# Moving the SiLU and output-gate products of the mixing stage from GpSimd to the Vector engine, two fused instructions per tile

A Trainium2 kernel in raw Bass, reviewed for correctness before it was run.

## The reference

~~~python
import numpy as np
import jax
import jax.numpy as jnp
def _softmax(x, axis=-1):
    return jax.nn.softmax(x, axis=axis)
def _gelu(x):
    return jax.nn.gelu(x, approximate=True)
def _silu(x):
    return jax.nn.silu(x)
def _sigmoid(x):
    return jax.nn.sigmoid(x)
def _layernorm(x, axis=-1, eps=1e-05):
    m = jnp.mean(x, axis=axis, keepdims=True)
    v = jnp.var(x, axis=axis, keepdims=True)
    return (x - m) / jnp.sqrt(v + eps)
def _scatter_add(tgt, idx, src, axis=0):
    return tgt.at[idx].add(src)
def _segment_sum(src, seg, n):
    return jax.ops.segment_sum(src, seg, n)
kernel_name = 'mk_recurrent_d1_jaxref_r8_ce7b84'
def setup_inputs(seed: int=0):
    np.random.seed(seed)
    _w = jnp.asarray
    def _L0_attn_setup():
        import jax, jax.numpy as jnp
        import numpy as np
        from jax.scipy.linalg import expm
        EPS = 1e-05
        def _layernorm(x, g, b):
            m = x.mean(-1, keepdims=True)
            v = ((x - m) ** 2).mean(-1, keepdims=True)
            return (x - m) / jnp.sqrt(v + EPS) * g + b
        H, S, K = (128, 64, 3)
        B, T = (4, 512)
        key = jax.random.key(seed)
        ks = jax.random.split(key, 12)
        sc = 0.02
        inp = {'x': jax.random.normal(ks[0], (B, T, H), jnp.float32), 'A': -jnp.abs(jax.random.normal(ks[1], (S, S), jnp.float32) * sc), 'dt_A': jnp.asarray(0.1, jnp.float32), 'B_w': jax.random.normal(ks[2], (S, H), jnp.float32) * sc, 'B_b': jnp.zeros((S,), jnp.float32), 'C_w': jax.random.normal(ks[3], (S, H), jnp.float32) * sc, 'C_b': jnp.zeros((S,), jnp.float32), 'D_w': jax.random.normal(ks[4], (H, S), jnp.float32) * sc, 'D_b': jnp.zeros((H,), jnp.float32), 'conv_w': jax.random.normal(ks[5], (H, 1, K), jnp.float32) * sc, 'conv_b': jnp.zeros((H,), jnp.float32), 'gate_w': jax.random.normal(ks[6], (2 * H, H), jnp.float32) * sc, 'gate_b': jnp.zeros((2 * H,), jnp.float32), 'ln_in_g': jnp.ones((H,), jnp.float32), 'ln_in_b': jnp.zeros((H,), jnp.float32), 'ln_st_g': jnp.ones((S,), jnp.float32), 'ln_st_b': jnp.zeros((S,), jnp.float32)}
        return inp
    _L0_attn_in = _L0_attn_setup()
    def _L0_ffn_setup():
        import jax, jax.numpy as jnp
        import numpy as np
        from jax.scipy.linalg import expm
        B, S, D, E, K, NROT = (2, 256, 128, 8, 2, 3)
        EPS = 1e-05
        def _gelu(x):
            return jax.nn.gelu(x, approximate=False)
        def _forward(x, ln_gamma, ln_beta, abel_w, abel_b, moe_gate_w, moe_gate_b, ew1, eb1, ew2, eb2, gens, gc_w, gc_b):
            residual = x
            mu = jnp.mean(x, axis=-1, keepdims=True)
            var = jnp.mean((x - mu) ** 2, axis=-1, keepdims=True)
            xn = (x - mu) * jax.lax.rsqrt(var + EPS) * ln_gamma + ln_beta
            abel_out = _gelu(xn @ abel_w + abel_b)
            logits = xn @ moe_gate_w + moe_gate_b
            topw, topi = jax.lax.top_k(logits, K)
            topw = jax.nn.softmax(topw, axis=-1)
            w_dense = jnp.sum(jax.nn.one_hot(topi, E, dtype=xn.dtype) * topw[..., None], axis=-2)
            h = _gelu(jnp.einsum('bsd,edh->ebsh', xn, ew1) + eb1[:, None, None, :])
            eo = jnp.einsum('ebsh,ehd->ebsd', h, ew2) + eb2[:, None, None, :]
            moe_out = jnp.einsum('ebsd,bse->bsd', eo, w_dense)
            for i in range(NROT):
                moe_out = moe_out @ expm(gens[i])
            combined = jnp.concatenate([abel_out, moe_out], axis=-1)
            gate = jax.nn.sigmoid(combined @ gc_w + gc_b)
            mixed = abel_out * (1.0 - gate) + moe_out * gate
            return residual + mixed
        key = jax.random.key(seed)
        ks = jax.random.split(key, 16)
        sc = 0.02
        x = jax.random.normal(ks[0], (B, S, D), jnp.float32)
        ln_gamma = 1.0 + sc * jax.random.normal(ks[1], (D,), jnp.float32)
        ln_beta = sc * jax.random.normal(ks[2], (D,), jnp.float32)
        abel_w = sc * jax.random.normal(ks[3], (D, D), jnp.float32)
        abel_b = sc * jax.random.normal(ks[4], (D,), jnp.float32)
        moe_gate_w = sc * jax.random.normal(ks[5], (D, E), jnp.float32)
        moe_gate_b = sc * jax.random.normal(ks[6], (E,), jnp.float32)
        ew1 = sc * jax.random.normal(ks[7], (E, D, 2 * D), jnp.float32)
        eb1 = sc * jax.random.normal(ks[8], (E, 2 * D), jnp.float32)
        ew2 = sc * jax.random.normal(ks[9], (E, 2 * D, D), jnp.float32)
        eb2 = sc * jax.random.normal(ks[10], (E, D), jnp.float32)
        g = sc * jax.random.normal(ks[11], (NROT, D, D), jnp.float32)
        gens = 0.5 * (g - jnp.swapaxes(g, -1, -2))
        gc_w = sc * jax.random.normal(ks[12], (2 * D, 1), jnp.float32)
        gc_b = sc * jax.random.normal(ks[13], (1,), jnp.float32)
        return dict(x=x, ln_gamma=ln_gamma, ln_beta=ln_beta, abel_w=abel_w, abel_b=abel_b, moe_gate_w=moe_gate_w, moe_gate_b=moe_gate_b, ew1=ew1, eb1=eb1, ew2=ew2, eb2=eb2, gens=gens, gc_w=gc_w, gc_b=gc_b)
    _L0_ffn_in = _L0_ffn_setup()
    _d = {'L0_attn_x': _L0_attn_in['x'], 'L0_attn_A': _L0_attn_in['A'], 'L0_attn_dt_A': _L0_attn_in['dt_A'], 'L0_attn_B_w': _L0_attn_in['B_w'], 'L0_attn_B_b': _L0_attn_in['B_b'], 'L0_attn_C_w': _L0_attn_in['C_w'], 'L0_attn_C_b': _L0_attn_in['C_b'], 'L0_attn_D_w': _L0_attn_in['D_w'], 'L0_attn_D_b': _L0_attn_in['D_b'], 'L0_attn_conv_w': _L0_attn_in['conv_w'], 'L0_attn_conv_b': _L0_attn_in['conv_b'], 'L0_attn_gate_w': _L0_attn_in['gate_w'], 'L0_attn_gate_b': _L0_attn_in['gate_b'], 'L0_attn_ln_in_g': _L0_attn_in['ln_in_g'], 'L0_attn_ln_in_b': _L0_attn_in['ln_in_b'], 'L0_attn_ln_st_g': _L0_attn_in['ln_st_g'], 'L0_attn_ln_st_b': _L0_attn_in['ln_st_b'], 'L0_ffn_ln_gamma': _L0_ffn_in['ln_gamma'], 'L0_ffn_ln_beta': _L0_ffn_in['ln_beta'], 'L0_ffn_abel_w': _L0_ffn_in['abel_w'], 'L0_ffn_abel_b': _L0_ffn_in['abel_b'], 'L0_ffn_moe_gate_w': _L0_ffn_in['moe_gate_w'], 'L0_ffn_moe_gate_b': _L0_ffn_in['moe_gate_b'], 'L0_ffn_ew1': _L0_ffn_in['ew1'], 'L0_ffn_eb1': _L0_ffn_in['eb1'], 'L0_ffn_ew2': _L0_ffn_in['ew2'], 'L0_ffn_eb2': _L0_ffn_in['eb2'], 'L0_ffn_gens': _L0_ffn_in['gens'], 'L0_ffn_gc_w': _L0_ffn_in['gc_w'], 'L0_ffn_gc_b': _L0_ffn_in['gc_b']}
    _x0 = _d['L0_attn_x']
    _d['L0_attn_x'] = jax.random.normal(jax.random.fold_in(jax.random.key(seed), 1), (8, 512, 128), dtype=_x0.dtype)
    del _x0
    return _d
def reference(L0_attn_x, L0_attn_A, L0_attn_dt_A, L0_attn_B_w, L0_attn_B_b, L0_attn_C_w, L0_attn_C_b, L0_attn_D_w, L0_attn_D_b, L0_attn_conv_w, L0_attn_conv_b, L0_attn_gate_w, L0_attn_gate_b, L0_attn_ln_in_g, L0_attn_ln_in_b, L0_attn_ln_st_g, L0_attn_ln_st_b, L0_ffn_ln_gamma, L0_ffn_ln_beta, L0_ffn_abel_w, L0_ffn_abel_b, L0_ffn_moe_gate_w, L0_ffn_moe_gate_b, L0_ffn_ew1, L0_ffn_eb1, L0_ffn_ew2, L0_ffn_eb2, L0_ffn_gens, L0_ffn_gc_w, L0_ffn_gc_b):
    def _L0_attn_ref(x, A, dt_A, B_w, B_b, C_w, C_b, D_w, D_b, conv_w, conv_b, gate_w, gate_b, ln_in_g, ln_in_b, ln_st_g, ln_st_b):
        import jax, jax.numpy as jnp
        import numpy as np
        from jax.scipy.linalg import expm
        EPS = 1e-05
        def _layernorm(x, g, b):
            m = x.mean(-1, keepdims=True)
            v = ((x - m) ** 2).mean(-1, keepdims=True)
            return (x - m) / jnp.sqrt(v + EPS) * g + b
        Bt, T, H = x.shape
        K = conv_w.shape[-1]
        pad = K // 2
        x_norm = _layernorm(x, ln_in_g, ln_in_b)
        xc = jnp.transpose(x_norm, (0, 2, 1))
        xc = jax.lax.conv_general_dilated(xc, conv_w, window_strides=(1,), padding=[(pad, pad)], dimension_numbers=('NCH', 'OIH', 'NCH'), feature_group_count=H)
        xc = xc + conv_b[None, :, None]
        x_norm = x_norm + jnp.transpose(xc, (0, 2, 1))
        gate_all = x_norm @ gate_w.T + gate_b
        gate, input_gate = (gate_all[..., :H], gate_all[..., H:])
        gate = jax.nn.sigmoid(gate)
        Bm = x_norm * jax.nn.sigmoid(input_gate) @ B_w.T + B_b
        Cm = x_norm @ C_w.T + C_b
        A_bar = expm(dt_A * A)
        def step(state, bc):
            b_t, c_t = bc
            s = state @ A_bar + b_t
            s = _layernorm(s, ln_st_g, ln_st_b)
            return (s, c_t * s)
        state0 = jnp.zeros((Bt, A.shape[0]), x.dtype)
        _, ys = jax.lax.scan(step, state0, (jnp.transpose(Bm, (1, 0, 2)), jnp.transpose(Cm, (1, 0, 2))))
        ssm = jnp.transpose(ys, (1, 0, 2))
        ssm = ssm @ D_w.T + D_b
        return ssm * gate
    def _L0_ffn_ref(x, ln_gamma, ln_beta, abel_w, abel_b, moe_gate_w, moe_gate_b, ew1, eb1, ew2, eb2, gens, gc_w, gc_b):
        import jax, jax.numpy as jnp
        import numpy as np
        from jax.scipy.linalg import expm
        B, S, D, E, K, NROT = (2, 256, 128, 8, 2, 3)
        EPS = 1e-05
        def _gelu(x):
            return jax.nn.gelu(x, approximate=False)
        def _forward(x, ln_gamma, ln_beta, abel_w, abel_b, moe_gate_w, moe_gate_b, ew1, eb1, ew2, eb2, gens, gc_w, gc_b):
            residual = x
            mu = jnp.mean(x, axis=-1, keepdims=True)
            var = jnp.mean((x - mu) ** 2, axis=-1, keepdims=True)
            xn = (x - mu) * jax.lax.rsqrt(var + EPS) * ln_gamma + ln_beta
            abel_out = _gelu(xn @ abel_w + abel_b)
            logits = xn @ moe_gate_w + moe_gate_b
            topw, topi = jax.lax.top_k(logits, K)
            topw = jax.nn.softmax(topw, axis=-1)
            w_dense = jnp.sum(jax.nn.one_hot(topi, E, dtype=xn.dtype) * topw[..., None], axis=-2)
            h = _gelu(jnp.einsum('bsd,edh->ebsh', xn, ew1) + eb1[:, None, None, :])
            eo = jnp.einsum('ebsh,ehd->ebsd', h, ew2) + eb2[:, None, None, :]
            moe_out = jnp.einsum('ebsd,bse->bsd', eo, w_dense)
            for i in range(NROT):
                moe_out = moe_out @ expm(gens[i])
            combined = jnp.concatenate([abel_out, moe_out], axis=-1)
            gate = jax.nn.sigmoid(combined @ gc_w + gc_b)
            mixed = abel_out * (1.0 - gate) + moe_out * gate
            return residual + mixed
        return _forward(x, ln_gamma, ln_beta, abel_w, abel_b, moe_gate_w, moe_gate_b, ew1, eb1, ew2, eb2, gens, gc_w, gc_b)
    x = L0_attn_x
    xn = _layernorm(x, axis=-1)
    s = _L0_attn_ref(xn, L0_attn_A, L0_attn_dt_A, L0_attn_B_w, L0_attn_B_b, L0_attn_C_w, L0_attn_C_b, L0_attn_D_w, L0_attn_D_b, L0_attn_conv_w, L0_attn_conv_b, L0_attn_gate_w, L0_attn_gate_b, L0_attn_ln_in_g, L0_attn_ln_in_b, L0_attn_ln_st_g, L0_attn_ln_st_b)
    g = _silu(_L0_ffn_ref(xn, L0_ffn_ln_gamma, L0_ffn_ln_beta, L0_ffn_abel_w, L0_ffn_abel_b, L0_ffn_moe_gate_w, L0_ffn_moe_gate_b, L0_ffn_ew1, L0_ffn_eb1, L0_ffn_ew2, L0_ffn_eb2, L0_ffn_gens, L0_ffn_gc_w, L0_ffn_gc_b))
    x = x + s * g
    return x
_drawn_inputs = setup_inputs
def setup_inputs(seed=0):
    import zlib
    import numpy as np
    out = dict(_drawn_inputs(seed))
    spreads = {'L0_attn_B_b': (0.0, 0.53),
     'L0_attn_C_b': (0.0, 0.676),
     'L0_attn_D_b': (0.0, 0.269),
     'L0_attn_conv_b': (0.0, 0.8),
     'L0_attn_gate_b': (0.0, 0.8),
     'L0_attn_ln_in_g': (1.0, 0.6),
     'L0_attn_ln_in_b': (0.0, 0.8),
     'L0_attn_ln_st_g': (1.0, 0.6),
     'L0_attn_ln_st_b': (0.0, 0.362)}
    factors = {'L0_attn_A': 8.0,
     'L0_attn_B_w': 8.0,
     'L0_attn_C_w': 3.028,
     'L0_attn_conv_w': 8.0,
     'L0_attn_gate_w': 8.0,
     'L0_ffn_ln_gamma': 8.0,
     'L0_ffn_ln_beta': 8.0,
     'L0_ffn_abel_w': 8.0,
     'L0_ffn_abel_b': 37.479,
     'L0_ffn_moe_gate_w': 8.0,
     'L0_ffn_moe_gate_b': 8.0,
     'L0_ffn_ew1': 8.0,
     'L0_ffn_eb1': 8.0,
     'L0_ffn_ew2': 8.0,
     'L0_ffn_eb2': 60.857,
     'L0_ffn_gens': 8.0,
     'L0_ffn_gc_w': 8.0}
    for name, (base, spread) in spreads.items():
        noise = np.random.default_rng([zlib.crc32(name.encode()), seed]).standard_normal(out[name].shape)
        drawn = base * np.exp(spread * noise) if base else spread * noise
        out[name] = jnp.asarray(drawn.astype(out[name].dtype))
    for name, factor in factors.items():
        out[name] = (out[name] * factor).astype(out[name].dtype)
    return out
~~~

## The kernel before

This version passed the check below.

Parts that the change does not touch are left out, as marked.

~~~python
from contextlib import ExitStack
import concourse.bass as bass
from concourse import mybir
ALU = mybir.AluOpType
ACT = mybir.ActivationFunctionType
AX_X = mybir.AxisListType.X
F32 = mybir.dt.float32
BF16 = mybir.dt.bfloat16
F32R = mybir.dt.float32r
P = 128
EPS = 1e-5
SCALE_STEPS = 5
TAYLOR = 10
UNROLL = 8
SEG = 16
ROUNDS = 5
MAGIC_ROUNDS = 2
TOLERANCE = 1e-5
ROOT_TOLERANCE = 4e-3
ds = bass.ds
ROOT_SCALE = 0.375 ** 0.5
ROOT_MAGIC = float(0x5F3759DF - 3051435)
ROOT_LINEAR = -1.25 / ROOT_SCALE
ROOT_CONST = 1.875
def build(nc, I, out):
    NB, T, H = I["L0_attn_x"].shape
    S = I["L0_attn_A"].shape[0]
    E, _, F = I["L0_ffn_ew1"].shape
    NROT = I["L0_ffn_gens"].shape[0]
    K = F // P
    SUB = T // P
    NS = NB * SUB
    L = T // SEG
    assert NB * SEG == P and L % UNROLL == 0 and S == 64
    assert H == P and T % P == 0 and F % P == 0 and NROT + 1 == 4 and SUB == 4 and E == 8
    with ExitStack() as ctx:
        sems = {}
        def sem(name):
            if name not in sems:
                sems[name] = ctx.enter_context(nc.semaphore(name))
            return sems[name]
        def sb(name, shape, dt=F32):
            return ctx.enter_context(nc.sbuf_tensor(name, shape, dt))
        banks = [ctx.enter_context(nc.psum_tensor(f"bank{i}", [P, 512], F32)) for i in range(8)]
# ... lines 45 to 106 left out
        X = sb("X", [P, NS, P])
# ... lines 108 to 118 left out
        CT = xaT[:, :, 0:2 * P].rearrange("p b (m n) -> p b m n", n=P)
# ... lines 120 to 126 left out
        XE, XT, EX, ET = (ex[:, i * 512:(i + 1) * 512].rearrange("p (m n) -> p m n", m=4) for i in range(4))
# ... lines 128 to 131 left out
        def buf(i):
            return fx[:, i * 512:(i + 1) * 512].rearrange("p (s h) -> p s h", s=SUB)
        abel, gate_t, silu_t, acc, diff, base, sc0, sc1 = (buf(i) for i in range(8))
        scaled = [sc0, sc1]
        dots = sb("dots", [P, 4, SUB])
        dot_a, dot_d, gc, gg = (dots[:, i] for i in range(4))
        zbuf = sb("zbuf", [P, 2, SUB, P])
        N_W = 19
# ... lines 140 to 157 left out
        with nc.Block() as front:
# ... lines 159 to 198 left out
            def _(pool):
                pool.memset(ident[:, :], 0.0).then_inc(sem("ident_zero"), 1)
                pool.wait_ge(sem("ident_zero"), 1)
                pool.affine_select(out=ident[:, :], in_=ident[:, :], compare_op=ALU.not_equal, fill=1.0, base=0,
                                   pattern=[[-1, P]], channel_multiplier=1).then_inc(sem("ident_ready"), 1)
                pool.memset(ones[:, :], 1.0).then_inc(sem("ones_ready"), 1)
# ... lines 205 to 208 left out
                pool.wait_ge(sem("shift_zero"), 1)
                pool.affine_select(out=shift[:, :], in_=shift[:, :], compare_op=ALU.not_equal, fill=1.0, base=1,
                                   pattern=[[-1, P]], channel_multiplier=1).then_inc(sem("shift_ones"), 1)
                pool.wait_ge(sem("shift_ones"), 1)
                pool.memset(shift[:, 0:P:SEG], 0.0)
                pool.memset(shift2[:, :], 0.0).then_inc(sem("shift2_zero"), 1)
                pool.wait_ge(sem("shift2_zero"), 1)
                pool.affine_select(out=shift2[:, :], in_=shift2[:, :], compare_op=ALU.not_equal, fill=1.0, base=2,
                                   pattern=[[-1, P]], channel_multiplier=1).then_inc(sem("shift2_ones"), 1)
                pool.wait_ge(sem("shift2_ones"), 1)
                pool.memset(shift2[:, 0:P:SEG], 0.0)
                pool.memset(shift2[:, 1:P:SEG], 0.0)
                pool.iota(iota_i[:, :], pattern=[[0, NS], [-1, E]], base=E, channel_multiplier=0).then_inc(sem("iota_ready"), 1)
                pool.wait_ge(sem("iota_ready"), 1)
                pool.tensor_copy(rank[:, :, :], iota_i[:, :].rearrange("p (s e) -> p s e", s=NS)).then_inc(sem("rank_ready"), 1)
# ... lines 224 to 266 left out
                for e in range(E):
                    if e == E // 2:
                        pool.wait_ge(sem("conv"), NB)
                        for b in (diff, base, gate_t, dots[:, :, :]):
                            pool.memset(b, 0.0)
                    split(ew1[0][:, e, :], ew1[1][:, e, :], ew1_in[:, e, :])
            @front.tensor
            def _(pe):
# ... lines 275 to 287 left out
                def gate_in(i):
                    pe.wait_ge(sem("conv"), i + 1)
                    if i < 2:
                        pe.wait_ge(sem("ew2T_copied"), i + 1)
                    else:
                        pe.wait_ge(sem("gate_read"), i - 1)
                    pe.matmul(banks[3 + i % 2][:, :], gate_wT[:, 1, :], xaT[:, conv_order[i], :], start=True, stop=True).then_inc(sem("gate_in"), 1)
# ... lines 295 to 300 left out
                def B_product(i):
                    pe.wait_ge(sem("gated"), min(2 * i + 3, NB))
                    if i >= 2:
                        pe.wait_ge(sem("B_copied"), i - 1)
                    elif i == 0:
                        pe.wait_ge(sem("ew2T_copied"), 3)
                        pe.wait_ge(sem("B_centred"), 1)
# ... lines 308 to 358 left out
                for k in range(SCALE_STEPS):
# ... lines 360 to 368 left out
                    if k < 3:
                        z_transposes(2 * k + 1)
                        z_transposes(2 * k + 2)
                    elif k == 3:
                        z_transposes(7)
                    else:
                        gate_in(0)
                    if k == 1:
                        router(0)
                    elif k >= 2:
                        router(2 * k - 3)
                        router(2 * k - 2)
# ... lines 381 to 411 left out
                for n in range(NB):
                    if n < 2:
                        pe.wait_ge(sem("gate_read"), NB)
                    else:
                        pe.wait_ge(sem("wdT_copied"), n - 1)
                    for s in range(SUB):
# ... lines 418 to 420 left out
            def _(act):
                xr = I["L0_attn_x"].rearrange("b (q k) h -> (b q) k h", k=L)
                for i in range(4):
                    part = slice(i * NS // 4, (i + 1) * NS // 4)
                    act.dma_start(X[:, part, :], xr[:, part, :]).then_inc(sem("x_loaded"), 16)
                def ew2_copy(q):
                    act.wait_ge(sem("ew2_T"), q + 1)
# ... lines 428 to 434 left out
                def conv_centre(i):
                    n = conv_order[i]
                    act.wait_ge(sem("affine"), n + 1)
                    act.activation(conv_tile(n), xpad[:, n * SUB + 1:(n + 1) * SUB + 1, :], ACT.Identity, bias=col["conv_b"], scale=conv_w1)\
                       .then_inc(sem("conv_centre"), 1)
                def gate(i):
                    act.wait_ge(sem("router"), conv_order[i] + 1)
                    act.wait_ge(sem("split"), conv_order[i] + 2)
# ... lines 443 to 472 left out
                for k in range(SCALE_STEPS + 1):
                    if k == 0:
                        act.wait_ge(sem("exp_T"), 1)
                    else:
                        act.wait_ge(sem("square_T"), k)
                    act.copy(ET[:, :, :], banks[2][:, :].rearrange("p (m n) -> p m n", m=4)).then_inc(sem("squared_T"), 1)
                    if k == 0:
                        affine(0)
                        act.wait_ge(sem("half_columns"), 1)
                    elif k <= 3:
                        affine(2 * k - 1)
                        affine(2 * k)
                    elif k == 4:
                        affine(7)
                        for i in range(3):
# ... lines 488 to 491 left out
                act.activation(junk_col[:, :], eps_col[:, :], ACT.Gelu)
                gate(0)
                conv_centre(6)
                conv_centre(7)
                gate(1)
                gate(2)
                gate(3)
                gate(4)
                gate(5)
                gate(6)
                gate(7)
                rotated_copy(0)
                rotated_copy(1)
# ... lines 505 to 516 left out
            def _(dve):
# ... lines 518 to 535 left out
                def conv(*tiles):
                    for i in tiles:
                        n = conv_order[i]
                        dve.wait_ge(sem("conv_centre"), i + 1)
                        if n == NB - 1:
                            dve.wait_ge(sem("edges"), 2)
                        elif n == 0:
                            dve.wait_ge(sem("edges"), 4)
                        else:
                            dve.wait_ge(sem("affine"), n + 2)
                        o = conv_tile(n)
# ... lines 547 to 558 left out
                def B_copy(i):
                    g = group_order[i]
                    dve.wait_ge(sem("B_proj"), i + 1)
                    dve.tensor_tensor(Dv[:, g * 8:g * 8 + 8, :], banks[5 * (1 - i % 2)][:, :].rearrange("p (k n) -> p k n", n=S),
                                      bias_all[:, 2, :].unsqueeze(1).broadcast_to([P, 8, S]), ALU.add).then_inc(sem("B_copied"), 1)
                def norm_statistics(part):
                    if part == 0:
                        dve.wait_ge(sem("stats"), NB)
                        dve.tensor_tensor(mean, st[:, :, 1], st[:, :, 4], ALU.add)
# ... lines 568 to 572 left out
                        dve.scalar_tensor_tensor(out=var, in0=tmp2, scalar=0.25, in1=var, op0=ALU.mult, op1=ALU.add).then_inc(sem("var_ready"), 1)
                    elif part == 1:
                        dve.wait_ge(sem("std_ready"), 1)
                        step(dve.reciprocal(r1, tmp), "norm_step")
                        step(dve.tensor_tensor(tmp2, r1, r1, ALU.mult), "norm_step")
                        dve.tensor_tensor(tmp2, tmp2, var, ALU.mult).then_inc(sem("var_ready"), 1)
                        dve.scalar_tensor_tensor(out=nm1, in0=mean, scalar=-1.0, in1=r1, op0=ALU.mult, op1=ALU.mult)
                    else:
                        dve.wait_ge(sem("std_ready"), 2)
                        step(dve.reciprocal(rz, tmp), "norm_step")
# ... lines 583 to 604 left out
                for k in range(TAYLOR - 1, 0, -1):
                    if k >= 6:
                        stats(2 * (9 - k))
                        stats(2 * (9 - k) + 1)
                    elif k >= 3:
                        norm_statistics(5 - k)
                    elif k == 2:
                        z_tile(0)
                    else:
                        z_tile(1)
                    dve.wait_ge(sem("taylor_product"), TAYLOR - k)
# ... lines 616 to 621 left out
                for k in range(SCALE_STEPS):
                    if k < 3:
                        z_tile(2 * k + 2)
                        if k < 2:
                            z_tile(2 * k + 3)
                    elif k == 3:
                        z_tile(7)
                    else:
                        conv(0)
                    dve.wait_ge(sem("square_T"), k + 1)
# ... lines 632 to 689 left out
        STEPS = ROUNDS * L
        TILE_STEPS = STEPS // NB
        HALVES = 4 * E
        assert STEPS == NB * TILE_STEPS and TILE_STEPS >= 18
        ring = sb("ring", [P, UNROLL, S])
        rs = sb("rs", [P, UNROLL])
# ... lines 696 to 713 left out
        HALF = UNROLL // 2
        PER = L + 1
        BASE = ROUNDS * PER
# ... lines 717 to 719 left out
        def state(r, k):
            return Wst[:, k, :] if r == ROUNDS - 1 else ring[:, k % UNROLL, :]
        def cubic(dve, out, z, y, name, count):
            dve.scalar_tensor_tensor(out=w_now, in0=z, scalar=ROOT_LINEAR, in1=z, op0=ALU.add, op1=ALU.mult).then_inc(sem("root_w"), 1)
# ... lines 724 to 732 left out
        def root(dve, r, k, prev):
            turn = r * L + k
            rho = Rho[:, k:k + 1]
            if r < MAGIC_ROUNDS:
# ... lines 737 to 739 left out
                cubic(dve, rho, z_now, y_now, "root", turn)
            else:
                z = z_all[:, k:k + 1]
                dve.tensor_tensor_reduce(sqj[:, :], prev, prev, guess_scale[:, k:k + 1], guess_eps[:, k:k + 1], ALU.mult, ALU.add, z)\
# ... lines 744 to 746 left out
        def vector_step(dve, r, k):
            turn = r * PER + k + 1
            prev = state(r, k - 1) if k else start_now
            dve.wait_ge(sem("state"), turn)
            dve.transpose(wT[:, :], prev).then_inc(sem("state_T"), 1)
# ... lines 752 to 762 left out
        def vector_boundary(dve, r):
# ... lines 764 to 774 left out
            if r < 2:
                dve.tensor_copy(kept_old if r == 0 else secant_y, psN2)
                if r == 1:
                    dve.tensor_copy(new_old, psN)
                dve.tensor_copy(start_now, psN).then_inc(sem("state"), 1)
            elif r < ROUNDS - 1:
                dve.wait_ge(sem("secant"), 7 * (r - 2) + 5)
                dve.tensor_tensor_reduce(sqk[:, :], secant_x, psN2, x_inverse, x_offset, ALU.mult, ALU.add, x_factor).then_inc(sem("secant"), 1)
# ... lines 783 to 787 left out
                dve.scalar_tensor_tensor(out=start_now, in0=secant_y, scalar=x_factor, in1=psN, op0=ALU.mult, op1=ALU.add).then_inc(sem("state"), 1)
            else:
                dve.tensor_tensor(gaps[:, 0:S], psN, start_now, ALU.subtract).then_inc(sem("gap"), 1)
            if MAGIC_ROUNDS - 1 <= r < ROUNDS - 1:
                dve.wait_ge(sem("guess"), r - MAGIC_ROUNDS + 2)
        def secant_part(dve, r, k):
            if r not in (2, 3):
                return
            if k == 1 and r == 3:
                dve.tensor_copy(secant_y, psK).then_inc(sem("kept"), 1)
            elif k == 2:
                if r == 3:
                    dve.wait_ge(sem("kept"), 1)
                dve.tensor_tensor(secant_x, secant_y, kept_old, ALU.subtract).then_inc(sem("secant"), 1)
            elif k == 3:
                dve.wait_ge(sem("secant"), 7 * (r - 2) + 1)
                dve.tensor_tensor_reduce(sqk[:, :], secant_x, secant_x, 1.0, 1e-30, ALU.mult, ALU.add, x_square).then_inc(sem("secant"), 1)
            elif k == 4:
                dve.wait_ge(sem("secant"), 7 * (r - 2) + 2)
                dve.reciprocal(x_inverse, x_square).then_inc(sem("secant"), 1)
            elif k == 5:
                dve.tensor_tensor_reduce(sqk[:, :], secant_x, secant_y, 1.0, 0.0, ALU.mult, ALU.add, x_dot).then_inc(sem("secant"), 1)
            elif k == 6:
                dve.wait_ge(sem("secant"), 7 * (r - 2) + 4)
                dve.wait_ge(sem("secant"), 7 * (r - 2) + 3)
                dve.scalar_tensor_tensor(out=x_offset, in0=x_dot, scalar=-1.0, in1=x_inverse, op0=ALU.mult, op1=ALU.mult).then_inc(sem("secant"), 1)
            elif k == 7 and r == 2:
                dve.tensor_copy(kept_old, secant_y).then_inc(sem("kept_moved"), 1)
        def vector_check(dve):
# ... lines 817 to 841 left out
        def vector_round(dve, r):
# ... lines 843 to 880 left out
            with dve.Fori(1, L // UNROLL) as j:
                for u in range(UNROLL):
                    if u % HALF == 0:
                        dve.wait_ge(sem("stored"), r * (2 * L // HALF) + j * 4 + 2 * (u // HALF) + 2)
                    dve.wait_ge(sem("state"), at + j * UNROLL + u + 1)
                    dve.tensor_copy(ends[:, :], Dv[:, ds(j * UNROLL + u, 1), :].squeeze(1)).then_inc(sem("d_copied"), 1)
                    dve.wait_ge(sem("d_copied"), r * (L - UNROLL) + (j - 1) * UNROLL + u + 1)
                    step(at + j * UNROLL + u + 1, r * L + j * UNROLL + u, ring[:, (u - 1) % UNROLL, :], u, ends[:, :])
# ... lines 889 to 899 left out
                    tensor_step(pe, BASE + r * PER + j * UNROLL + u + 1)
            tensor_boundary(pe, BASE + r * PER + PER)
        def pool_round(pool, r):
            with pool.Fori(0, L // UNROLL) as j:
                for h in range(2):
                    at = j * UNROLL + h * HALF
                    part = slice(h * HALF, (h + 1) * HALF)
                    pool.wait_ge(sem("state"), BASE + r * PER + j * UNROLL + (h + 1) * HALF + 1)
                    pool.tensor_copy(Wst[:, ds(at, HALF), :], ring[:, part, :]).then_inc(sem("stored"), 1)
                    pool.tensor_copy(Rho[:, ds(at, HALF)], rs[:, part]).then_inc(sem("stored"), 1)
        def fallback(eng, one_round):
            eng.wait_ge(sem("agreed"), 1)
            settled = eng.value_load(agreed[0:1, 0:1], min_val=0, max_val=1)
            with eng.If(settled < 1):
                with eng.Fori(0, SEG) as r:
                    one_round(eng, r)
            eng.end_ifs()
        gc_w_sum = gate_w[:, 0]
        junk = scratch[:, 0:2 * P].rearrange("p (a h) -> p a h", a=2)
        factor = gi_all[:, :, :].rearrange("p b (s h) -> p (b s) h", s=SUB)
        bH = banks[1:5]
        bE = banks[5:7]
        bR = banks[7]
        bR4 = bR[:, :].rearrange("p (s h) -> p s h", s=SUB)
        def vector_dot(dve, x, w, o, s, name):
            dve.tensor_tensor_reduce(junk[:, s % 2, :], x[:, s, :], w, 1.0, 0.0, ALU.mult, ALU.add, o[:, s:s + 1]).then_inc(sem(name), 1)
        def vector_mix(dve, n, s):
            if s == 0:
                dve.wait_ge(sem("difference"), n + 1)
            if s in (2, 3):
                dve.wait_ge(sem("dot_moe"), n * SUB + s - 1)
            if s < SUB:
                vector_dot(dve, diff, gc_w_all[:, P:2 * P], dot_d, s, "dot_moe")
            else:
                dve.wait_ge(sem("dot_moe"), (n + 1) * SUB)
                dve.wait_ge(sem("dot_abel"), (n + 1) * SUB)
                dve.tensor_tensor(gc, dot_a, dot_d, ALU.add).then_inc(sem("mix_dot"), 1)
        def scalar_mix(act, n, part):
            if part == 0:
                act.wait_ge(sem("mix_dot"), n + 1)
                act.activation(gg, gc, ACT.Tanh, scale=0.5, bias=half_gc_b).then_inc(sem("mix_tanh"), 1)
                act.wait_ge(sem("mix_tanh"), n + 1)
                act.activation(gg, gg, ACT.Copy, scale=0.5, bias=0.5).then_inc(sem("mix_gate"), 1)
                act.wait_ge(sem("mix_gate"), n + 1)
                for s in range(SUB):
                    t = act.activation(pulled[:, s, :], diff[:, s, :], ACT.Copy, scale=gg[:, s:s + 1])
                t.then_inc(sem("pulled"), 1)
            else:
                act.wait_ge(sem("ffn"), n + 1)
                act.activation(silu_t, base, ACT.Tanh, scale=0.5).then_inc(sem("silu_tanh"), 1)
        def pool_mix(pool, n, part):
            if part == 0:
                pool.wait_ge(sem("pulled"), n + 1)
                pool.wait_ge(sem("base"), n + 1)
                pool.tensor_tensor(base, base, pulled[:, :, :], ALU.add).then_inc(sem("ffn"), 1)
            elif part == 1:
                pool.wait_ge(sem("silu_tanh"), n + 1)
                pool.tensor_tensor(silu_t, silu_t, base, ALU.mult).then_inc(sem("silu_product"), 1)
            elif part == 2:
                pool.wait_ge(sem("silu_product"), n + 1)
                pool.tensor_tensor(base, silu_t, base, ALU.add).then_inc(sem("silu"), 1)
            elif part == 3:
                pool.wait_ge(sem("silu"), n + 1)
                pool.wait_ge(sem("gate"), n + 1)
                pool.tensor_tensor(gate_t, gate_t, base, ALU.mult).then_inc(sem("gate_product"), 1)
            else:
                pool.wait_ge(sem("gate_product"), n + 1)
                pool.tensor_tensor(factor[:, ds(n * SUB, SUB), :], gate_t, base, ALU.add).then_inc(sem("mixed"), 1)
        with nc.Block() as block:
            @block.tensor
            def _(pe):
                def layer1(n, e, k):
                    if k == 0:
                        pe.wait_ge(sem("hidden"), n * E + e + 1)
                    x_tile = [xf[:, a, n, :] for a in range(2)]
                    t = split_product(pe, bH[(e % 2) * 2 + k][:, :], [w[:, e, k * P:(k + 1) * P] for w in ew1], x_tile)
                    if k == K - 1:
                        t.then_inc(sem("pre_hidden"), 1)
                def layer2(n, e, h):
                    if h == 0:
                        pe.wait_ge(sem("hidden"), n * E + e + 3)
                        pe.wait_ge(sem("scaled"), n * E + e + 1)
                    for s in range(h * SUB // 2, (h + 1) * SUB // 2):
                        for k in range(K):
                            t = pe.matmul(bE[e % 2][:, s * P:(s + 1) * P], hT[:, e % 2, k, s * P:(s + 1) * P], ew2[:, e, k, :],
                                          start=(k == 0), stop=(k == K - 1))
                    if h == 1:
                        t.then_inc(sem("expert_out"), 1)
                def experts_bias(n, subtiles):
                    if subtiles[0] == 0:
                        pe.wait_ge(sem("CT_copied"), n + 1)
                    for s in subtiles:
                        t = pe.matmul(bR[:, s * P:(s + 1) * P], wdT_all[:, n * SUB + s, :], eb2r[:, :], start=True, stop=True)
                    t.then_inc(sem("expert_bias"), 1)
                def abel_pre(n, subtiles):
                    if subtiles[0] == 0:
                        pe.wait_ge(sem("sum_started"), n + 1)
                        pe.matmul(bR[:, :], ones3[:, :], abel_b3, start=True, stop=False)
                    for s in subtiles:
                        t = split_product(pe, bR[:, s * P:(s + 1) * P], [xf[:, a, n, s * P:(s + 1) * P] for a in range(2)], abel_w, False, s == SUB - 1)
                    t.then_inc(sem("abel_pre"), 1)
                def gate_pre(n):
                    pe.wait_ge(sem("abel"), n + 1)
                    pe.matmul(bR[:, :], ones3[:, :], gate_b3, start=True, stop=False)
                    for s in range(SUB):
                        t = pe.matmul(bR[:, s * P:(s + 1) * P], xaT[:, n, s * P:(s + 1) * P], gate_wT[:, 0, :], start=False, stop=(s == SUB - 1))
                    t.then_inc(sem("gate_pre"), 1)
                def C_proj(n):
                    pe.wait_ge(sem("gate"), n + 2)
                    pe.matmul(bR[:, :], C_wT[:, :, :].rearrange("p a n -> p (a n)"), xaT[:, n, :], start=True, stop=True).then_inc(sem("C_proj"), 1)
                def expert_half(n, h):
                    g, m = divmod(h - 2, 4)
                    if h < 2:
                        layer1(n, 0, h)
                    elif m >= 2:
                        layer2(n, g, m - 2)
                    elif g < E - 1:
                        layer1(n, g + 1, m)
                    else:
                        layer2(n, E - 1, m)
                for r in range(ROUNDS):
                    for k in range(L):
                        if r == 3 and k == 1:
                            pe.wait_ge(sem("state_T"), r * PER + k + 1)
                            pe.matmul(psK, shift[:, :], start_now, start=True, stop=True)
# ... lines 1025 to 1041 left out
            def _(act):
                act.sem_inc(sem("hidden"), 2)
                act.sem_inc(sem("scaled"), 2)
                act.sem_inc(sem("gate"), 1)
                act.sem_inc(sem("CT_copied"), 1)
                act.activation(junk_col[:, :], eps_col[:, :], ACT.Gelu)
                with act.Fori(0, NB) as n:
                    def gelus(e):
                        act.wait_ge(sem("pre_hidden"), n * E + e + 1)
                        if e >= 2:
                            act.wait_ge(sem("expert_out"), n * E + e - 1)
                        else:
                            act.wait_ge(sem("expert_out_seen"), n * E + e + 1)
                        for k in range(K):
                            t = act.activation(hT[:, e % 2, k, :], bH[(e % 2) * 2 + k][:, :], ACT.Gelu, bias=eb1_col[:, e, k:k + 1])
                        t.then_inc(sem("hidden"), 1)
                    def scale(e):
                        act.wait_ge(sem("expert_out"), n * E + e + 1)
                        act.wait_ge(sem("added"), n * E + e + 1)
                        for s in range(SUB):
                            w = wd[:, ds(n * SUB + s, 1), e:e + 1].squeeze(1)
                            t = act.activation(scaled[e % 2][:, s, :], bE[e % 2][:, s * P:(s + 1) * P], ACT.Copy, scale=w)
                        t.then_inc(sem("scaled"), 1)
                        act.sem_inc(sem("expert_out_seen"), 1)
                    gelus(0)
                    gelus(1)
                    scale(0)
                    act.wait_ge(sem("expert_bias"), 2 * (n + 1))
                    act.wait_ge(sem("difference"), n + 1)
                    act.copy(acc, bR4).then_inc(sem("sum_started"), 1)
                    gelus(2)
                    scale(1)
                    gelus(3)
                    scale(2)
                    gelus(4)
                    scalar_mix(act, n, 0)
                    act.wait_ge(sem("abel_pre"), 2 * (n + 1))
                    act.wait_ge(sem("dot_abel"), (n + 1) * SUB)
                    act.wait_ge(sem("base"), n + 1)
                    act.activation(abel, bR4, ACT.Gelu).then_inc(sem("abel"), 1)
                    scale(3)
                    gelus(5)
                    scale(4)
                    scalar_mix(act, n, 1)
                    gelus(6)
                    scale(5)
                    gelus(7)
                    scale(6)
                    act.wait_ge(sem("mixed"), n + 1)
                    for s in range(SUB):
                        q = n * SUB + s
                        t = act.activation(base[:, s, :], X[:, ds(q, 1), :].squeeze(1), ACT.Identity, scale=r1[:, ds(q, 1)], bias=nm1[:, ds(q, 1)])
                    t.then_inc(sem("residual"), 1)
                    act.wait_ge(sem("gate_pre"), n + 1)
                    act.activation(gate_t, bR4, ACT.Tanh, scale=0.5).then_inc(sem("gate"), 1)
                    act.wait_ge(sem("C_proj"), n + 1)
                    for a in range(2):
                        half = slice(a * S, (a + 1) * S)
                        t = act.activation(CT[half, ds(n, 1), :, :].squeeze(1), bR[half, :].rearrange("p (m a h) -> p m a h", m=2, a=2)[:, :, a, :],
                                           ACT.Identity, bias=C_b_col[half])
                    t.then_inc(sem("CT_copied"), 1)
                    scale(7)
                scalar_mix(act, NB, 0)
                scalar_mix(act, NB, 1)
            @block.vector
            def _(dve):
                dve.sem_inc(sem("dot_abel"), SUB)
                dve.tensor_tensor(gc_w_sum, gc_w_all[:, 0:P], gc_w_all[:, P:2 * P], ALU.add).then_inc(sem("gc_sum"), 1)
                dve.wait_ge(sem("gc_sum"), 1)
                dve.memset(start_now[:, :], 0.0).then_inc(sem("state"), 1)
                for r in range(ROUNDS):
                    for k in range(L):
                        vector_step(dve, r, k)
                        n, i = divmod(r * L + k, TILE_STEPS)
                        if 3 <= i <= 3 + SUB:
                            vector_mix(dve, n, i - 3)
                        if 12 <= i < 12 + SUB:
                            dve.wait_ge(sem("abel"), n + 1)
                            vector_dot(dve, abel, gc_w_sum, dot_a, i - 12, "dot_abel")
                        secant_part(dve, r, k)
                    vector_boundary(dve, r)
                for part in range(5):
                    vector_mix(dve, NB, part)
                vector_check(dve)
                fallback(dve, vector_round)
            @block.gpsimd
            def _(pool):
                pool.sem_inc(sem("stored"), 2)
                pool.sem_inc(sem("added"), 2)
                pool.sem_inc(sem("expert_out_seen"), 2)
                pool.sem_inc(sem("difference"), 1)
                pool.sem_inc(sem("base"), 1)
                with pool.Fori(0, NB) as n:
                    def add(e):
                        pool.wait_ge(sem("scaled"), n * E + e + 3)
                        if e == 0:
                            pool.wait_ge(sem("sum_started"), n + 1)
                        else:
                            pool.wait_ge(sem("added"), n * E + e + 2)
                        pool.tensor_tensor(acc, acc, scaled[e % 2], ALU.add).then_inc(sem("added"), 1)
                    add(0)
                    add(1)
                    add(2)
                    pool_mix(pool, n, 0)
                    add(3)
                    add(4)
                    pool_mix(pool, n, 1)
                    pool_mix(pool, n, 2)
                    add(5)
                    pool_mix(pool, n, 3)
                    pool_mix(pool, n, 4)
                    add(6)
                    add(7)
                    pool.wait_ge(sem("added"), n * E + E + 2)
                    pool.wait_ge(sem("abel"), n + 1)
                    pool.wait_ge(sem("pulled"), n + 1)
                    pool.wait_ge(sem("mix_dot"), n + 1)
                    pool.tensor_tensor(diff, acc, abel, ALU.subtract).then_inc(sem("difference"), 1)
                    pool.wait_ge(sem("residual"), n + 1)
                    pool.tensor_tensor(base, base, abel, ALU.add).then_inc(sem("base"), 1)
                for part in range(5):
                    pool_mix(pool, NB, part)
                fallback(pool, pool_round)
        outb = gi.rearrange("p b (s h) -> p b s h", s=SUB)
        with nc.Block() as block:
            @block.vector
            def _(dve):
                H2 = L // 4
                for g in range(4):
                    part = slice(g * H2, (g + 1) * H2)
                    r = Rho[:, g * H2 + 1:(g + 1) * H2 + 1]
                    dve.tensor_tensor(Wst[:, part, :], Wst[:, part, :], r.unsqueeze(2).broadcast_to([P, H2, S]), ALU.mult).then_inc(sem("normalised"), 1)
                for g in range(4):
                    part = slice(g * 4, (g + 1) * 4)
                    dve.wait_ge(sem("state_affine"), g + 1)
                    cs = csT[:, part, :].rearrange("p (b m) n -> p b m n", m=2)
                    dve.tensor_tensor(cs, cs, CT[:, 2 * g:2 * g + 2], ALU.mult).then_inc(sem("csT"), 1)
                for n in range(NB):
                    dve.wait_ge(sem("ssm"), n + 1)
                    dve.scalar_tensor_tensor(out=outb[:, n], in0=banks[4 + n % 4][:, :].rearrange("p (s h) -> p s h", s=SUB), scalar=0.25,
                                             in1=factor[:, (n + 1) * SUB:(n + 2) * SUB, :], op0=ALU.mult, op1=ALU.mult).then_inc(sem("gated_ssm"), 1)
                    if n % 2:
                        dve.wait_ge(sem("gated_ssm"), n + 1)
                        dve.tensor_tensor(outb[:, n], outb[:, n], X[:, n * SUB:(n + 1) * SUB, :], ALU.add).then_inc(sem("odd_rows"), 1)
            @block.gpsimd
            def _(pool):
                for n in range(0, NB, 2):
                    pool.wait_ge(sem("gated_ssm"), n + 1)
                    pool.tensor_tensor(outb[:, n], outb[:, n], X[:, n * SUB:(n + 1) * SUB, :], ALU.add).then_inc(sem("even_rows"), 1)
            @block.tensor
            def _(pe):
                for g in range(4):
                    pe.wait_ge(sem("normalised"), g + 1)
                    for q in range(4 * g, 4 * g + 4):
                        t = pe.transpose(banks[g][:, (q % 4) * P:(q % 4 + 1) * P], Wst[:, 2 * q:2 * q + 2, :].rearrange("p k n -> p (k n)"), ident[:, :])
                    t.then_inc(sem("cs_T"), 1)
                for n in range(NB):
                    pe.wait_ge(sem("csT"), n // 2 + 1)
                    if n >= 4:
                        pe.wait_ge(sem("gated_ssm"), n - 3)
                    pe.matmul(banks[4 + n % 4][:, :], ones3[:, :], D_b3, start=True, stop=False)
                    for s in range(SUB):
                        t = pe.matmul(banks[4 + n % 4][:, s * P:(s + 1) * P], csT[:, 2 * n + s // 2, :], D_wT[:, s % 2, :],
                                      start=False, stop=(s == SUB - 1))
                    t.then_inc(sem("ssm"), 1)
            @block.scalar
            def _(act):
                for g in range(4):
                    act.wait_ge(sem("cs_T"), g + 1)
                    act.activation(csT[:, g * 4:g * 4 + 4, :], banks[g][:, :].rearrange("p (k n) -> p k n", k=4), ACT.Identity,
                                   scale=col["ln_st_g"], bias=col["ln_st_b"]).then_inc(sem("state_affine"), 1)
            @block.sync
            def _(sp):
                rows_out = out.rearrange("b (q k) h -> (b q) k h", k=L)
                for n in range(NB):
                    sp.wait_ge(sem("odd_rows" if n % 2 else "even_rows"), n // 2 + 1)
                    sp.dma_start(rows_out[:, n * SUB:(n + 1) * SUB, :], outb[:, n]).then_inc(sem("out_stored"), 16)
                sp.wait_ge(sem("out_stored"), 16 * NB)
_INS = ["L0_attn_x", "L0_attn_A", "L0_attn_dt_A", "L0_attn_B_w", "L0_attn_B_b", "L0_attn_C_w", "L0_attn_C_b", "L0_attn_D_w",
# ... lines 1221 to 1224 left out
def kernel(**inputs):
# ... lines 1226 to 1231 left out
    for name in _INS:
# ... lines 1233 to 1236 left out
        I[name] = nc.dram_tensor(f"in_{name}", a.shape, _mybir.dt.from_np(a.dtype), kind="ExternalInput").ap()
    out = nc.dram_tensor("out_0", inputs["L0_attn_x"].shape, _mybir.dt.float32, kind="ExternalOutput").ap()
# ... lines 1239 to 1242 left out
~~~

## The change

The mixing stage ended with four GpSimd `tensor_tensor` calls per tile: two that form base·(tanh+1) and two that form base·(gate+1). The new `vector_factor` does each pair as one `scalar_tensor_tensor` on the Vector engine, (in0 + 1)·in1, and writes the product into `factor`. It is issued at step 17 of each 20-step tile in the unrolled recurrence and once more for the last tile after the rounds. Tile 0's call is omitted because it would only fill the placeholder slot of `factor`, and of `pool_mix` GpSimd is left with part 0.

~~~diff
--- before.py
+++ after.py
@@ -951,21 +951,15 @@
             if part == 0:
                 pool.wait_ge(sem("pulled"), n + 1)
                 pool.wait_ge(sem("base"), n + 1)
                 pool.tensor_tensor(base, base, pulled[:, :, :], ALU.add).then_inc(sem("ffn"), 1)
-            elif part == 1:
-                pool.wait_ge(sem("silu_tanh"), n + 1)
-                pool.tensor_tensor(silu_t, silu_t, base, ALU.mult).then_inc(sem("silu_product"), 1)
-            elif part == 2:
-                pool.wait_ge(sem("silu_product"), n + 1)
-                pool.tensor_tensor(base, silu_t, base, ALU.add).then_inc(sem("silu"), 1)
-            elif part == 3:
-                pool.wait_ge(sem("silu"), n + 1)
-                pool.wait_ge(sem("gate"), n + 1)
-                pool.tensor_tensor(gate_t, gate_t, base, ALU.mult).then_inc(sem("gate_product"), 1)
-            else:
-                pool.wait_ge(sem("gate_product"), n + 1)
-                pool.tensor_tensor(factor[:, ds(n * SUB, SUB), :], gate_t, base, ALU.add).then_inc(sem("mixed"), 1)
+        def vector_factor(dve, n):
+            dve.wait_ge(sem("silu_tanh"), n + 1)
+            dve.scalar_tensor_tensor(out=base, in0=silu_t, scalar=1.0, in1=base, op0=ALU.add, op1=ALU.mult).then_inc(sem("silu"), 1)
+            dve.wait_ge(sem("silu"), n + 1)
+            dve.wait_ge(sem("gate"), n + 1)
+            dve.scalar_tensor_tensor(out=factor[:, n * SUB:(n + 1) * SUB, :], in0=gate_t, scalar=1.0, in1=base, op0=ALU.add, op1=ALU.mult)\
+               .then_inc(sem("mixed"), 1)
         with nc.Block() as block:
             @block.tensor
             def _(pe):
                 def layer1(n, e, k):
@@ -1117,12 +1111,15 @@
                             vector_mix(dve, n, i - 3)
                         if 12 <= i < 12 + SUB:
                             dve.wait_ge(sem("abel"), n + 1)
                             vector_dot(dve, abel, gc_w_sum, dot_a, i - 12, "dot_abel")
+                        if i == 17 and n:
+                            vector_factor(dve, n)
                         secant_part(dve, r, k)
                     vector_boundary(dve, r)
                 for part in range(5):
                     vector_mix(dve, NB, part)
+                vector_factor(dve, NB)
                 vector_check(dve)
                 fallback(dve, vector_round)
             @block.gpsimd
             def _(pool):
@@ -1144,13 +1141,9 @@
                     add(2)
                     pool_mix(pool, n, 0)
                     add(3)
                     add(4)
-                    pool_mix(pool, n, 1)
-                    pool_mix(pool, n, 2)
                     add(5)
-                    pool_mix(pool, n, 3)
-                    pool_mix(pool, n, 4)
                     add(6)
                     add(7)
                     pool.wait_ge(sem("added"), n * E + E + 2)
                     pool.wait_ge(sem("abel"), n + 1)
@@ -1158,10 +1151,9 @@
                     pool.wait_ge(sem("mix_dot"), n + 1)
                     pool.tensor_tensor(diff, acc, abel, ALU.subtract).then_inc(sem("difference"), 1)
                     pool.wait_ge(sem("residual"), n + 1)
                     pool.tensor_tensor(base, base, abel, ALU.add).then_inc(sem("base"), 1)
-                for part in range(5):
-                    pool_mix(pool, NB, part)
+                pool_mix(pool, NB, 0)
                 fallback(pool, pool_round)
         outb = gi.rearrange("p b (s h) -> p b s h", s=SUB)
         with nc.Block() as block:
             @block.vector
~~~

## The check

The check is the build for the chip, then a run in the instruction-level simulator with its race detector on. The run must end, and the outputs must be finite and agree with the reference within bounds. The ways it can end:

A. it passes
B. a data race: two accesses to the same memory (SBUF, PSUM or DRAM) that nothing orders, a PSUM bank conflict among them
C. a semaphore race: a wait that different increments can meet, or an increment or clear that is not ordered with a wait and can change what the wait sees
D. deadlock or hang: instructions wait on each other for ever, whether the build finds the cycle, the simulator stops, or the run times out
E. NaN or inf turns up in an output or on the way
F. wrong values: finite, but they differ from the reference by more than the check allows
G. a read of memory that was never written or still holds another tile's data, or an access out of bounds
H. the build refuses the kernel: no space, an operand or instruction that the hardware rules do not allow, or a check of the builder such as low-precision accumulation
I. the chip stops the program with an error

## The review, before the run

Sizes: L = 512/16 = 32, STEPS = 5·32 = 160, NB = 8, TILE_STEPS = 20. In the vector block n therefore runs 0..7 and i runs 0..19, so `i == 17` occurs once per tile.

**Semaphores `mixed` and `silu` (least trusted).** In the old loop GpSimd ran parts 1 to 4 in every trip, n = 0 included, and again for NB. Each of the two semaphores rose 9 times, with trip n bringing it to n+1. The new code calls `vector_factor` under `if i == 17 and n:` and then for NB, so each rises 8 times and call n brings it only to n.

The consumers still use the old numbering. The scalar loop, which the change does not touch, has `act.wait_ge(sem("mixed"), n + 1)` before it rewrites `base`. Inside `vector_factor` there is `dve.wait_ge(sem("silu"), n + 1)`.

An initial credit would close the gap. The visible credits are `hidden`, `scaled`, `gate`, `CT_copied`, `dot_abel`, `stored`, `added`, `expert_out_seen`, `difference` and `base`. Neither `mixed` nor `silu` is among them, and the diff adds none. An older credit in the omitted lines is not plausible: the previous version's waits would then have passed one trip early. Part 3 could have read `base` before part 2 wrote it, and the race detector passed that version.

**Trip 0 by engine.**
- Scalar runs `scalar_mix(act, 0, 1)`, so `silu_tanh` = 1. It continues through `scale(6)`, so `scaled` = 2 + 7 = 9, and then waits for `mixed` >= 1 with the count at 0.
- GpSimd reaches `add(7)`, which waits for `scaled` >= 10. That increment belongs to `scale(7)`, which Scalar issues after the `mixed` wait. GpSimd never reaches `difference`, which stays at its credit of 1.
- Vector skips the call at n = 0. At n = 1, i = 3 it meets `dve.wait_ge(sem("difference"), n + 1)`, which needs 2.
- The first increment of `mixed` lies beyond that, at n = 1, i = 17. It also sits behind `silu_tanh` >= 2, which Scalar's second trip would supply.

The cycle is closed: Scalar waits on Vector, Vector on GpSimd, and GpSimd on Scalar. The tensor engine then starves on `state_T` or on the expert semaphores.

Even with Scalar released, call n = 1 raises `silu` to 1 and then waits for 2 on the same engine. A credit of one on both semaphores would make the counts match, and so would both waits at n.

**Data ordering, apart from the counts.**
- `base`: GpSimd's `ffn`, then Scalar's tanh, then `silu_tanh`, then Vector. The residual overwrite is behind `mixed`. The chain is sound.
- `silu_t`: written by Scalar under `ffn`, whose GpSimd `base` wait follows the previous tile's residual, itself behind `mixed`. Safe.
- `gate_t`: Vector waits for `gate` >= n+1, which with the credit of one is trip n-1's write. The next write follows `mixed` in Scalar's program order. Safe.
- The second fused instruction reads what the first wrote, on the same engine. The Trainium skill's VectorE page says the pipeline drain does not make that safe, so a wait is right in kind and only its number is wrong.

**Placement at step 17.** `silu_tanh` in trip n needs the experts up to `scale(4)`. At 32 expert halves over 20 steps, that is about step 14 if the halves are spread evenly. `dot_abel` carries a credit of SUB. No further cycle was found in the visible schedule.

**Shapes and reads.** `factor` must already hold 36 rows, since the old NB call wrote rows 32 to 35. Rows 0 to 3 are no longer written, and the final block reads from `(n + 1) * SUB`, so that is harmless. Operands are fp32 in SBUF with matching shapes, and `scalar_tensor_tensor` with an immediate is already used in this kernel. No PSUM bank is touched by the change.

**Numerics.** (tanh+1)·base equals tanh·base + base up to rounding. The 0.25 applied at the output still absorbs both halvings.

A 1%, B 1%, C 1%, D 95%, E 0%, F 1%, G 0%, H 1%, I 0%

Forecast: D

## The result

The version deadlocked.

~~~text
DeadlockException: Deadlock detected!
simulate(): machine quiescent with 17 timeline(s) still parked — deadlock:
  core 0 I-1384: parked on DeviceAcquire { device: Engine { engine: PE, component: WAIT_STAGE }, role: OTHER, parts: DeviceParts { mask: 65535, mode: 0 } }
  core 0 I-1384: parked on SemWait { wait: SyncWait { sync_type: semaphore, id: 194, ant_name: Some("gate"), wait_mode: sem_ge_imm, wait_value: Some(2), wait_reg: None }, receive_overhead_ns: 29 }
  core 0 I-1386: parked on DeviceAcquire { device: Engine { engine: PE, component: WAIT_STAGE }, role: OTHER, parts: DeviceParts { mask: 65535, mode: 0 } }
  core 0 I-4840: parked on SemWait { wait: SyncWait { sync_type: semaphore, id: 183, ant_name: Some("product"), wait_mode: sem_ge_imm, wait_value: Some(21), wait_reg: None }, receive_overhead_ns: 7 }
  core 0 I-4842: parked on DeviceAcquire { device: Engine { engine: DVE, component: WAIT_STAGE }, role: OTHER, parts: DeviceParts { mask: 65535, mode: 0 } }
  core 0 I-4843: parked on DeviceAcquire { device: Engine { engine: DVE, component: WAIT_STAGE }, role: OTHER, parts: DeviceParts { mask: 65535, mode: 0 } }
  core 0 I-4845: parked on DeviceAcquire { device: Engine { engine: DVE, component: WAIT_STAGE }, role: OTHER, parts: DeviceParts { mask: 65535, mode: 0 } }
  core 0 I-4847: parked on DeviceAcquire { device: Engine { engine: DVE, component: WAIT_STAGE }, role: OTHER, parts: DeviceParts { mask: 65535, mode: 0 } }
  core 0 I-4849: parked on DeviceAcquire { device: Engine { engine: DVE, component: WAIT_STAGE }, role: OTHER, parts: DeviceParts { mask: 65535, mode: 0 } }
  core 0 I-4851: parked on DeviceAcquire { device: Engine { engine: DVE, component: WAIT_STAGE }, role: OTHER, parts: DeviceParts { mask: 65535, mode: 0 } }
  core 0 I-4853: parked on DeviceAcquire { device: Engine { engine: DVE, component: WAIT_STAGE }, role: OTHER, parts: DeviceParts { mask: 65535, mode: 0 } }
  core 0 I-7547: parked on SemWait { wait: SyncWait { sync_type: semaphore, id: 188, ant_name: Some("scaled"), wait_mode: sem_ge_reg, wait_value: None, wait_reg: Some("Pool_tmp_7544") }, receive_overhead_ns: 8 }
  core 0 I-7640: parked on SemWait { wait: SyncWait { sync_type: semaphore, id: 97, ant_name: Some("barrier_Pool_Activation_PE_DVE_SP_release"), wait_mode: sem_ge_imm, wait_value: Some(1), wait_reg: None }, receive_overhead_ns: 0 }
  core 0 I-7845: parked on SemWait { wait: SyncWait { sync_type: semaphore, id: 210, ant_name: Some("mixed"), wait_mode: sem_ge_reg, wait_value: None, wait_reg: Some("Activation_tmp_4149") }, receive_overhead_ns: 4 }
[cut]
~~~

## The repair

A later version passed the same check. Against the failing version:

~~~diff
--- before.py
+++ after.py
@@ -1106,19 +1106,19 @@
                 for r in range(ROUNDS):
                     for k in range(L):
                         vector_step(dve, r, k)
                         n, i = divmod(r * L + k, TILE_STEPS)
                         if 3 <= i <= 3 + SUB:
                             vector_mix(dve, n, i - 3)
                         if 12 <= i < 12 + SUB:
                             dve.wait_ge(sem("abel"), n + 1)
                             vector_dot(dve, abel, gc_w_sum, dot_a, i - 12, "dot_abel")
-                        if i == 17 and n:
+                        if i == 17:
                             vector_factor(dve, n)
                         secant_part(dve, r, k)
                     vector_boundary(dve, r)
                 for part in range(5):
                     vector_mix(dve, NB, part)
                 vector_factor(dve, NB)
                 vector_check(dve)
                 fallback(dve, vector_round)
             @block.gpsimd
~~~

## Why

The fault is the guard in `if i == 17 and n:`. In the version that passed, GpSimd ran the four products in every trip n = 0..7 and once more for NB. `mixed` therefore rose nine times and trip n brought it to n+1.

The guard drops the call for n = 0, so `mixed` rises eight times and call n brings it only to n. No line of the change gives the missing count back. Scalar still waits with `act.wait_ge(sem("mixed"), n + 1)`, which in trip 0 needs 1.

**Where each engine stands**

- **Scalar.** In each trip it runs `scalar_mix(act, n, 1)`, goes on to `scale(6)` and waits for `mixed`. Only after that wait come the `gate_t` tanh that increments `gate`, and `scale(7)`. The log parks Scalar on `mixed` with the value in a register.
- **Tensor.** It is parked on `gate` with wait_value 2. That is `pe.wait_ge(sem("gate"), n + 2)` in `C_proj` for n = 0. The visible credit on `gate` is 1, so trip 0's tanh has not run, and that places Scalar's `mixed` wait in trip 0.
- **Vector.** It is parked on `product` >= 21, with later Vector instructions queued behind it. The lines that wait on and increment `product` are left out. If it counts one per recurrence step, as `state` does, 21 is step 20, which is n = 1, i = 0. The first `vector_factor` stands at step 20 + 17 = 37 (r = 1, k = 5), so it comes later in Vector's order.
- **GpSimd.** It is parked on `scaled`. At Scalar's stop the count is the credit of 2 plus `scale(0)` to `scale(6)`, so 9. The first unmet wait is `add(7)` in trip 0, which needs 10.

The cycle has three engines. Scalar waits for Vector's first `mixed`. Vector waits for `product`, which the log and the recurrence structure point to as Tensor's. Tensor waits for Scalar's `gate`. GpSimd is starved by Scalar and closes no arc that the run needed. The barrier wait in the log is a likely consequence.

A second shortage lies behind the first. Call n = 1 would raise `silu` to 1 and then wait for 2 on the same engine. The run did not reach it.

**The repair**

One line changes: `if i == 17 and n:` becomes `if i == 17:`. Call 0 now stands at step 17 (r = 0, k = 17).

Its waits can be met. `silu_tanh` >= 1 comes from Scalar's trip 0 ahead of its `mixed` wait. `gate` >= 1 is the credit, and `silu` >= 1 is the call's own first increment. `mixed` becomes 1, Scalar continues, and the nth call again leaves both semaphores at n+1.

This cures the fault, since the increments match the waits again and the version passed. Call 0 fills rows 0 to 3 of `factor`, which the output block never reads, because it starts at `(n + 1) * SUB`. The call was needed for its semaphore counts. The repair has no unrelated lines.

**What is not settled**

The log is cut, and `product`'s producer and Tensor's per-step order are in lines left out. A credit of one on both `mixed` and `silu` would give the same counts (not run).

## On a chip

The same harm would be expected on a chip: Scalar would wait on `mixed` for an increment that lies beyond its own progress, and the run would end in a timeout. This rests on the code's counts and on the Trainium skill's page on debugging hangs, which names unsatisfiable semaphore waits as a usual cause; no chip run is shown.

## The review in hindsight

The forecast and the cause were right. The deciding step compared increments per semaphore with the consumers' unchanged numbering: "each rises 8 times and call n brings it only to n". It then looked for a credit and found none. Its count of `scaled` (9 against the 10 that `add(7)` needs) is consistent with the log, which names the semaphore but holds the awaited value in a register.

The cycle it drew is not the one that stopped the run. It had Vector stop at n = 1, i = 3 on `difference`, and wrote "The tensor engine then starves on `state_T` or on the expert semaphores". The log shows Tensor on `gate` >= 2 and Vector on `product` >= 21.

The printed `C_proj` has `pe.wait_ge(sem("gate"), n + 2)`, and in each trip, the initial credit aside, Scalar raises `gate` only after its `mixed` wait. The review followed `gate` only as an ordering for `gate_t`, and never listed Tensor among its waiters. GpSimd's stall is a side effect and not an arc that the run needed.

## What to carry to other kernels

When work that increments a semaphore moves to another engine or gains a condition, recount its increments against every wait on it, in code the change does not touch as well. A call whose data nobody reads may still be needed for its count, so skipping such a call in the first trip needs a credit or renumbered waits, and then a fresh check of every access that the old wait ordered. To find who stalls, list every semaphore that the blocked engine raises after its wait, and every engine that waits on each.
